# A change to a kernel

A Trainium2 kernel in raw Bass for eight cores. Each change is traced through the code before it is run; then its result is given, and at the end why.

## The inputs

The reference program's inputs, by name, type and shape, before any split over the cores:

~~~text
L0_attn_hidden_states: float32 [8, 2048, 1024]
L0_attn_Wq: float32 [256, 1024]
L0_attn_Wk: float32 [256, 1024]
L0_attn_Wv: float32 [1024, 1024]
L0_attn_Wo: float32 [1024, 1024]
L0_attn_g_weight: float32 [64]
L0_ffn_W1: float32 [4096, 1024]
L0_ffn_b1: float32 [4096]
L0_ffn_W2: float32 [1024, 4096]
L0_ffn_b2: float32 [1024]
~~~

## The kernel

This version passes the check below.

~~~python
import contextlib
import math
import numpy as np
import concourse.bass as bass
import concourse.mybir as mybir
from concourse.bass_utils import run_bass_kernel_spmd
F32 = mybir.dt.float32
BF16 = mybir.dt.bfloat16
AF = mybir.ActivationFunctionType
ALU = mybir.AluOpType
AX = mybir.AxisListType.X
T = 2048
D = 1024
E = 64
FF = 4096
NT = 16
KD = 8
NI = 32
NJ = 32
SC = 1.0 / math.sqrt(32.0)
BI = 4.0 / math.sqrt(32.0)
KB = 1024
SBUF_BASE = 16512
EMPTIED_BY = {"q": "D", "k": "D", "qk": "D", "qg": "A", "qv": "A", "s": "A",
              "vk": "A", "v": "A", "kx": "A", "q2": "A", "vv": "A", "v1": "A", "t": "A",
              "wo": "D", "th": "D"}
TH_SLOT = 26
TH2_J = 20
def ln_tiles(i):
    if i == 0:
        return (5,)
    if i == 1:
        return (6, 7)
    return (i + 6,) if i <= 9 else ()
def turned_first(i):
    return (i + 4,) if i in (1, 2) else (i + 5,) if 3 <= i <= 10 else ()
def turned_late(i):
    return {0: (4,), 2: (7,)}.get(i, ())
def own_unit(n):
    if 16 <= n < 28:
        return ("kx", n)
    return ("v", n) if n % 16 == 15 else ("vk", n)
def side_unit(i):
    B, ph = i // 4, i % 4
    if i < 16:
        base = 16 + 4 * (B - 1)
        if ph == 2:
            return ("qk", B + 1)
        if ph == 3:
            return ("qv" if B else "qg", B + 1)
        if B:
            return (("vv", base), ("v1", base + 2))[ph]
    elif B < 7 and ph in (1, 2):
        return (("qk", "qg")[ph - 1], B + 1)
    return None
def side_value(B):
    return 16 + 4 * (B - 2) + 3
def value_unit(n):
    if not 16 <= n < 28:
        return own_unit(n)
    m, r = divmod(n - 16, 4)
    return (("vv", n), ("vv", n - 1), ("v1", n), ("qv", m + 2))[r]
def square_unit(B):
    return ("qv" if 2 <= B <= 4 else "qg", B)
N_FIRST = 18
N_SETUP = 27
def unit_table():
    order = [("q", 0), ("k", 0), ("qg", 0)]
    for i in range(NI):
        order += [("s", i)]
        if i == 0:
            order += [("vk", 0)]
        order += [("t", t) for t in turned_first(i)]
        if i + 1 < NI:
            order += [own_unit(i + 1)]
            if (i + 1) % 16:
                order += [("q2", i + 1)]
        order += [("t", t) for t in turned_late(i)]
        if i >= 19:
            order += [("wo", i - 3)]
        if side_unit(i) is not None:
            order += [side_unit(i)]
        if i == TH_SLOT:
            order += [("th", 0)]
    return order + [("wo", 29), ("wo", 30), ("wo", 31)]
UNITS = unit_table()
UID = {u: n for n, u in enumerate(UNITS)}
A_DONE = []
D_DONE = []
for _kind, _n in UNITS:
    A_DONE.append((A_DONE[-1] if A_DONE else 0) + (EMPTIED_BY[_kind] == "A"))
    D_DONE.append((D_DONE[-1] if D_DONE else 0) + (EMPTIED_BY[_kind] == "D"))
PAIR_NO = [(n - UID[("s", 31)]) % 2 for n in range(len(UNITS))]
assert PAIR_NO[UID[("wo", 28)]] == 1
PAIR_NO[UID[("wo", 29)]] = 1
PAIR_NO[UID[("wo", 30)]] = 0
PAIR_NO[UID[("wo", 31)]] = 2
LAST_ON_PAIR = [max([m for m in range(n) if PAIR_NO[m] == PAIR_NO[n]], default=None)
                for n in range(len(UNITS))]
LOADS = [("a1", n) for n in range(16)] + [("t1", n) for n in range(13)]
LOADS += [("t2", 0), ("t1", 13), ("t2", 1), ("t1", 14), ("t2", 2), ("t1", 15)]
LOADS += [("t2", n) for n in range(3, 16)]
LID = {x: n for n, x in enumerate(LOADS)}
STG = [n % 2 for n in range(len(LOADS))]
STG[LID[("t2", 14)]] = 1
STG[LID[("t2", 15)]] = 1
ORD = [STG[:n + 1].count(STG[n]) for n in range(len(LOADS))]
Q_BEFORE = {("a1", 2): 3, ("a1", 6): 4, ("a1", 9): 5, ("a1", 13): 6, ("t1", 1): 7}
T_PE = 4
A1_DVE = list(range(10, 16))
A1_ACT = list(range(16, 26))
def updates(i):
    return i + 1 if i < 15 else i
def pair_of(g):
    if g < 4:
        return ("SS", "ST", "ST", "W")[g]
    return ("SS", "ST", "W", "Y")[g % 4]
def build_program():
    nc = bass.Bass("TRN2", target_bir_lowering=False)
    x_d = nc.dram_tensor("x", [T, D], F32, kind="ExternalInput").ap()
    wqk_d = nc.dram_tensor("wqk", [2, 128, KD, 256], F32, kind="ExternalInput").ap()
    wv_d = nc.dram_tensor("wv", [2, KD, 128, 512], F32, kind="ExternalInput").ap()
    wo_d = nc.dram_tensor("wo", [KD, 2, 128, 512], F32, kind="ExternalInput").ap()
    g_d = nc.dram_tensor("g128", [128, 1], F32, kind="ExternalInput").ap()
    w1_d = nc.dram_tensor("w1r", [16, 4, 128, 512], F32, kind="ExternalInput").ap()
    b1_d = nc.dram_tensor("b1r", [128, 32], F32, kind="ExternalInput").ap()
    w2_d = nc.dram_tensor("w2r", [16, 4, 128, 512], F32, kind="ExternalInput").ap()
    b2_d = nc.dram_tensor("b2r", [1, D], F32, kind="ExternalInput").ap()
    out_d = nc.dram_tensor("out", [T, D], F32, kind="ExternalOutput").ap()
    res_scr = nc.dram_tensor("res_scr", [T, D], F32, kind="Internal").ap()
    def at(name, shape, dt, off_kb):
        return nc.alloc_sbuf_tensor_at(name, shape, dt,
                                       offset=SBUF_BASE + int(off_kb * KB))
    xnT = at("xnT", [128, NT, KD, 128], BF16, 0)
    stg = at("stg", [128, 2, 2048], F32, 32)
    consts = at("consts", [128, 384], F32, 204)
    b2bc = at("b2bc", [128, D], BF16, 205.5)
    w1t = at("w1t", [128, 6, KD, 128], BF16, 48)
    hT = at("hT", [128, NJ, T], BF16, 76)
    w2t = ([at(f"w2t{u}", [128, 4, 512], BF16, 60 + 4 * u) for u in range(4)]
           + [at("w2t4", [128, 4, 512], BF16, 52),
              at("w2t5", [128, 4, 512], BF16, 56),
              at("w2t6", [128, 4, 512], BF16, 48)]
           + [at(f"w2t{7 + u}", [128, 4, 512], BF16, 4 * u) for u in range(7)]
           + [at("w2t14", [128, 4, 512], BF16, 64)]
           + [at("w2t15", [128, 4, 512], BF16, 60)])
    stg2 = at("stg2", [128, 2, 2048], F32, 188)
    xs = at("xs", [128, 2, 512], F32, 28)
    res = at("res", [128, 2, 512], F32, 32)
    osb = at("osb", [128, 2, 512], F32, 36)
    rst = at("rst", [128, 2, D], F32, 68)
    wqk = at("wqk_sb", [128, 2, KD, 256], BF16, 76)
    wv = at("wv_sb", [128, 2, KD, 512], BF16, 84)
    xr = at("xr", [128, 4, D], F32, 60)
    xn_tm = at("xn_tm", [128, 2, D], BF16, 200)
    ident = at("ident", [128, 128], BF16, 196.25)
    hio = at("hio", [128, 8], F32, 48.25)
    htmp = at("htmp", [128, 8], F32, 48.5)
    hmask = at("hmask", [128, 8], F32, 48.75)
    wo = at("wo_sb", [128, KD, D], BF16, 100)
    yT = at("yT", [128, NT, KD, 128], BF16, 116)
    qblk = at("qblk", [128, 2, 8, 512], BF16, 148)
    qkT = at("qkT", [128, 2, 2, 512], BF16, 164)
    vk = at("vk", [128, 2, 1024], BF16, 168)
    v2 = at("v2", [128, 12, 512], BF16, 48)
    kf0 = at("kf0", [128, 2, 8, 8, 16], BF16, 172)
    kf1 = at("kf1", [128, 2, 2, 128], BF16, 176)
    qf0 = at("qf0", [128, 2, 8, 128], BF16, 177)
    Am = at("Am", [128, 2, 8, 128], BF16, 181)
    qf1 = at("qf1", [128, 2, 2, 512], BF16, 185)
    st0 = at("st0", [128, 512], BF16, 189)
    st1 = at("st1", [128, 2, 256], BF16, 190)
    ysq = at("ysq", [128, 512], BF16, 191)
    ytm = at("ytm", [128, 2, 512], BF16, 192)
    L0 = at("L0", [128, 8, 8, 16], BF16, 194)
    L1 = at("L1", [128, 8, 8], BF16, 196)
    KX = at("KX", [128, 8, 64], BF16, 196.5)
    tril = at("tril", [128, 128], BF16, 197.5)
    tril05 = at("tril05", [128, 128], BF16, 197.75)
    tio = at("tio", [128, 8, 16], F32, 198)
    Ix = at("Ix", [128, 8, 25], BF16, 198.5)
    Bh = at("Bh", [128, 8], F32, 199)
    mio = at("mio", [128, 2, 4], F32, 199.25)
    mtmp = at("mtmp", [128, 4], F32, 199.5)
    m1 = at("m1", [128, 2, 4], F32, 199.75)
    C_G, C_EPS, C_BI, C_Z, C_O, C_J = 0, 1, 2, 3, 4, 12
    C_S1, C_S2, C_TH, C_T1, C_T1N, C_T2, C_T2N = 5, 6, 7, 8, 9, 10, 11
    C_A1, C_A2 = 16, 32
    C_B1 = 48
    C_ST = 80
    C_MV = 104
    C_SD = 108
    C_RC = 110
    C_SS = 112
    C_SR = 128
    C_RI = 144
    C_ONES = 256
    def cc(col, n=1):
        return consts[:, col:col + n]
    nc.const_aps.register(F32, 0.0, cc(C_Z))
    nc.const_aps.register(F32, 1.0, cc(C_O))
    pSS = nc.alloc_psum_tensor("pSS", [128, 1024], F32)
    pST = nc.alloc_psum_tensor("pST", [128, 1024], F32)
    pY = nc.alloc_psum_tensor("pY", [128, 1024], F32)
    pW = nc.alloc_psum_tensor("pW", [128, 1024], F32)
    PAIR = {"SS": pSS, "ST": pST, "Y": pY, "W": pW}
    def out_bank(n):
        t = (pSS, pSS, pST, pST, pW, pW, pY, pY)[n % 8]
        return t[:, 512 * (n % 2):512 * (n % 2) + 512]
    def bank(key, half=0):
        t = (pSS, pW, pY)[PAIR_NO[UID[key]]]
        return t[:, 512 * half:512 * half + 512]
    def banks(key):
        return (pSS, pW, pY)[PAIR_NO[UID[key]]][:]
    ctx = contextlib.ExitStack()
    def S(name):
        return ctx.enter_context(nc.semaphore(name))
    class Ring:
        def __init__(self, name, k):
            self.s = [S(f"{name}{n}") for n in range(k)]
        def inc(self, dma, i):
            dma.then_inc(self.s[i % len(self.s)], 16)
        def wait_done(self, e, i):
            e.wait_ge(self.s[i % len(self.s)], 16 * (i // len(self.s) + 1))
    dC = S("dC"); dB2 = S("dB2"); dX = Ring("dX", 4); dA2 = Ring("dA2", 2)
    dQK = [S("dQK0"), S("dQK1")]; dV0 = [S("dV0a"), S("dV0b")]; dV1 = [S("dV1a"), S("dV1b")]; dWO = S("dWO")
    dQS = S("dQS"); dQP = S("dQP"); dQR = S("dQR"); dYT = Ring("dYT", 2); dXS = Ring("dXS", 2)
    dRS = Ring("dRS", 2); dRL = Ring("dRL", 2); dO = Ring("dO", 2)
    dL = [S("dL0"), S("dL1")]
    sIO = S("sIO"); sMS = S("sMS"); sSU = S("sSU")
    sLB = S("sLB"); sLA = S("sLA"); sLS = S("sLS"); sLR = S("sLR"); sXN = S("sXN")
    pWU = S("pWU"); pYD = S("pYD"); pU = S("pU"); pH = S("pH")
    pTH = S("pTH"); pO = S("pO"); pT = S("pT")
    aT = S("aT"); aW = S("aW"); aYS = S("aYS"); aRS = S("aRS"); aS0 = S("aS0")
    sA1 = S("sA1"); sA1D = S("sA1D"); sA2 = S("sA2"); aG = S("aG")
    dQM = S("dQM"); dMK = S("dMK"); dW = S("dW"); dKF = S("dKF"); dRD = S("dRD"); dRC = S("dRC")
    dNM = S("dNM"); dS1 = S("dS1"); sTR = S("sTR"); sTH = S("sTH"); sTC = S("sTC")
    sWOG = S("sWOG"); sT1 = S("sT1"); sT2 = S("sT2"); sTA = S("sTA")
    dRB = S("dRB"); dRX = S("dRX"); dOE = S("dOE")
    def load_done(e, key):
        n = LID[key]
        e.wait_ge(dL[STG[n]], 16 * ORD[n])
    def unit_filled(e, key):
        e.wait_ge(pWU, UID[key] + 1)
    def unit_emptied(e, key):
        if EMPTIED_BY[key[0]] == "A":
            e.wait_ge(aW, A_DONE[UID[key]])
        else:
            e.wait_ge(dW, D_DONE[UID[key]])
    def bank_free(e, key):
        m = LAST_ON_PAIR[UID[key]]
        if m is not None:
            unit_emptied(e, UNITS[m])
    def q_ready(e, B):
        unit_emptied(e, ("qk" if B else "q", B))
    def k_ready(e, B):
        unit_emptied(e, ("qk" if B else "k", B))
    TURN = (pW, pSS, pST, pY)
    def turned(e, t):
        if t < T_PE:
            e.wait_ge(aT, t + 1)
        else:
            unit_emptied(e, ("t", t))
    def values(n):
        return v2[:, n - 16, :] if 16 <= n < 28 else vk[:, n % 2, 0:512]
    def q_block(e, B, heads, done):
        q_ready(e, B)
        for h in heads:
            e.dma_start(out=qblk[16 * h:16 * h + 16, B % 2, h, :],
                        in_=qkT[16 * h:16 * h + 16, B % 2, 0, :]).then_inc(done, 16)
    def sync_stream(e):
        def x_in(t):
            dX.inc(e.dma_start(out=xr[:, t % 4, :],
                               in_=x_d[t * 128:(t + 1) * 128, :]), t)
        def x_next(t):
            e.wait_ge(sXN, t + 1)
            if t == 0:
                e.wait_ge(dQK[0], 16)
            elif t <= 2:
                e.wait_ge(dV0[t - 1], 16)
            if t + 4 < NT:
                x_in(t + 4)
        for t in range(4):
            x_in(t)
        e.dma_start(out=cc(C_G), in_=g_d).then_inc(dC, 16)
        e.dma_start(out=consts[:, C_B1:C_B1 + 32], in_=b1_d).then_inc(dC, 16)
        def q_raw(B):
            q_ready(e, B)
            for g in range(2):
                e.dma_start(out=qf1[64:128, B % 2, g, :],
                            in_=qkT[64 * g:64 * g + 64, B % 2, 0, :]).then_inc(dQR, 16)
        def y_out(i):
            e.wait_ge(dNM, i + 1)
            if i >= 2:
                dYT.wait_done(e, i - 2)
            dYT.inc(e.dma_start(
                out=yT[:, i % 16, 4 * (i // 16):4 * (i // 16) + 4, :],
                in_=ytm[:, i % 2, :].rearrange("p (b i) -> p b i", b=4, i=128),
                transpose=True), i)
        def res_out(c):
            unit_emptied(e, ("wo", 16 + c))
            dRS.inc(e.dma_start(out=res_scr[c * 128:(c + 1) * 128, :],
                                in_=rst[:, c % 2, :]), c)
        for t in range(3):
            x_next(t)
        e.wait_ge(sMS, 4)
        q_raw(0)
        for t in (3, 4):
            x_next(t)
        for i in range(NI):
            if i >= 1:
                y_out(i - 1)
            for t in ln_tiles(i):
                x_next(t)
            if side_unit(i) is not None and side_unit(i)[0] == "qk":
                q_block(e, i // 4 + 1, range(4), dQS)
                q_raw(i // 4 + 1)
            if i >= 19:
                res_out(i - 19)
        y_out(31)
        dYT.wait_done(e, 31)
        for n in range(16):
            if n < 3:
                res_out(13 + n)
            if n >= 2:
                e.wait_ge(sA2, n - 1)
            dA2.inc(e.dma_start(
                out=stg2[:, n % 2, :].rearrange("p (m f) -> p m f", m=4, f=512),
                in_=w2_d[n].rearrange("m p f -> p m f")), n)
        def res_in(n):
            t, dh = (n % 16), n // 16
            if n >= 2:
                e.wait_ge(dOE, n - 1)
            dRL.inc(e.dma_start(out=res[:, n % 2, :],
                                in_=res_scr[t * 128:(t + 1) * 128,
                                            dh * 512:(dh + 1) * 512]), n)
            if n >= 2:
                e.wait_ge(dRX, n - 1)
            dXS.inc(e.dma_start(out=xs[:, n % 2, :],
                                in_=x_d[t * 128:(t + 1) * 128,
                                        dh * 512:(dh + 1) * 512]), n)
        def final_out(n):
            t, dh = (n % 16), n // 16
            e.wait_ge(dOE, n + 1)
            dO.inc(e.dma_start(out=out_d[t * 128:(t + 1) * 128,
                                         dh * 512:(dh + 1) * 512],
                               in_=osb[:, n % 2, :]), n)
        e.wait_ge(sT2, 14)
        for c in (14, 15):
            dRS.wait_done(e, c)
        e.wait_ge(pH, 2 * NJ)
        res_in(0)
        res_in(1)
        for n in range(32):
            final_out(n)
            if n + 2 < 32:
                res_in(n + 2)
        for n in (30, 31):
            dO.wait_done(e, n)
    def gp_stream(e):
        e.iota(tio[:].rearrange("p a b -> p (a b)"), [[1, 128]], base=0,
               channel_multiplier=-1,
               allow_small_or_imprecise_dtypes=True).then_inc(sIO, 1)
        e.iota(hio[:], [[-16, 8]], base=0, channel_multiplier=1,
               allow_small_or_imprecise_dtypes=True).then_inc(sIO, 1)
        e.iota(mio[:, 0, :], [[-8, 4]], base=0, channel_multiplier=1,
               allow_small_or_imprecise_dtypes=True).then_inc(sIO, 1)
        e.iota(mio[:, 1, :], [[-16, 4]], base=-64, channel_multiplier=1,
               allow_small_or_imprecise_dtypes=True).then_inc(sIO, 1)
        e.wait_ge(sSU, N_FIRST)
        e.memset(m1[:], 0.0).then_inc(sMS, 1)
        e.memset(kf1[:].rearrange("p a g t -> p (a g t)"), 1.0).then_inc(sMS, 1)
        e.memset(qf1[:].rearrange("p a g t -> p (a g t)"), 1.0).then_inc(sMS, 1)
        e.memset(qblk[:, 1, :, :].rearrange("p h t -> p (h t)").bitcast(F32),
                 0.0).then_inc(sMS, 1)
        for t in range(3):
            dX.wait_done(e, t)
        e.dma_start(out=wqk[:, 0, :, :], in_=wqk_d[0]).then_inc(dQK[0], 16)
        dX.wait_done(e, 3)
        for n in range(2):
            e.dma_start(out=wv[:, 0, 4 * n:4 * n + 4, :],
                        in_=wv_d[0, 4 * n:4 * n + 4].rearrange("k p f -> p k f")
                        ).then_inc(dV0[n], 16)
        def slot(i):
            e.wait_ge(dMK, i + 1)
        for n in range(2):
            slot(n)
            e.dma_start(out=wv[:, 1, 4 * n:4 * n + 4, :],
                        in_=wv_d[1, 4 * n:4 * n + 4].rearrange("k p f -> p k f")
                        ).then_inc(dV1[n], 16)
        q_block(e, 1, range(4, 8), dQP)
        for n, i in enumerate((3, 4, 5, 7)):
            if i == 7:
                q_block(e, 2, range(4, 8), dQP)
            slot(i)
            e.dma_start(
                out=wo[:, 2 * n:2 * n + 2, :].rearrange("p k (h f) -> p (k h) f",
                                                        h=2, f=512),
                in_=wo_d[2 * n:2 * n + 2].rearrange("k h p f -> p (k h) f")
            ).then_inc(dWO, 16)
        slot(8)
        e.dma_start(out=wqk[:, 1, :, :], in_=wqk_d[1]).then_inc(dQK[1], 16)
        e.dma_start(out=b2bc[:], in_=b2_d.broadcast_to([128, D])).then_inc(dB2, 16)
        for n, (kind, u) in enumerate(LOADS):
            if (kind, u) in Q_BEFORE:
                q_block(e, Q_BEFORE[(kind, u)], range(4, 8), dQP)
            before = [m for m in range(n) if STG[m] == STG[n]]
            if before:
                was, wu = LOADS[before[-1]]
                if was == "a1" and wu < len(A1_DVE):
                    e.wait_ge(sA1D, wu + 1)
                elif was == "a1":
                    e.wait_ge(sA1, wu + 1 - len(A1_DVE))
                else:
                    e.wait_ge({"t1": sT1, "t2": sT2}[was], wu + 1)
            src = w1_d[u] if kind in ("a1", "t1") else w2_d[u]
            e.dma_start(out=stg[:, STG[n], :].rearrange("p (m f) -> p m f", m=4, f=512),
                        in_=src.rearrange("m p f -> p m f")).then_inc(dL[STG[n]], 16)
    def vec_stream(e):
        su = [0]
        def pub(ins):
            su[0] += 1
            ins.then_inc(sSU, 1)
        def fence():
            e.wait_ge(sSU, su[0])
        def ln_a(t):
            dX.wait_done(e, t)
            s6 = C_ST + 12 * (t % 2)
            e.bn_stats(cc(s6, 6), xr[:, t % 4, 0:512]).then_inc(sLB, 1)
            e.bn_stats(cc(s6 + 6, 6), xr[:, t % 4, 512:1024]).then_inc(sLB, 1)
            e.wait_ge(sLB, 2 * t + 2)
            e.bn_aggr(cc(C_MV + 2 * (t % 2), 2), cc(s6, 12)).then_inc(sLA, 1)
        def ln_b(t):
            e.wait_ge(sLS, t + 1)
            e.reciprocal(cc(C_RC + t % 2), cc(C_SD + t % 2)).then_inc(sLR, 1)
            if t >= T_PE + 2:
                unit_filled(e, ("t", t - 2))
            elif t >= 2:
                e.wait_ge(pT, t - 1)
            e.wait_ge(sLR, t + 1)
            e.tensor_scalar(xn_tm[:, t % 2, :], xr[:, t % 4, :],
                            cc(C_MV + 2 * (t % 2)), cc(C_RC + t % 2),
                            ALU.subtract, ALU.mult).then_inc(sXN, 1)
        pub(e.memset(cc(C_EPS), 1e-5))
        pub(e.memset(cc(C_BI), BI))
        pub(e.memset(cc(C_Z), 0.0))
        pub(e.memset(cc(C_O), 1.0))
        pub(e.memset(consts[:, C_ONES:C_ONES + 128], 1.0))
        e.wait_ge(sIO, 2)
        t2 = tio[:].rearrange("p a b -> p (a b)")
        pub(e.tensor_single_scalar(ident[:], t2, 0.0, ALU.is_equal))
        pub(e.tensor_single_scalar(Ix[:, :, 0:16], tio[:], 0.0, ALU.is_equal))
        pub(e.tensor_single_scalar(Ix[:, :, 16:25], tio[:, :, 0:9], 0.0,
                                   ALU.is_equal))
        pub(e.tensor_single_scalar(htmp[:], hio[:], 0.0, ALU.is_ge))
        pub(e.tensor_single_scalar(tril[:], t2, 0.0, ALU.is_ge))
        fence()
        pub(e.scalar_tensor_tensor(hmask[:], hio[:], 15.0, htmp[:], ALU.is_le,
                                   ALU.mult))
        pub(e.tensor_reduce(Bh[:], Ix[:, :, 0:16], AX, ALU.add))
        pub(e.tensor_copy(L0[:, :, 0, :], Ix[:, :, 0:16]))
        ixw = Ix[:, :, 1:17]
        window = bass.AP(ixw.tensor, ixw.offset,
                         [list(ixw.ap[0]), [25, 8], [1, 7], [1, 16]])
        pub(e.tensor_tensor(L0[:, :, 1:8, :],
                            Ix[:, :, 0:16].unsqueeze(2).broadcast_to([128, 8, 7, 16]),
                            window, ALU.add))
        pub(e.tensor_tensor(L1[:], Ix[:, :, 0:8], Ix[:, :, 8:16], ALU.add))
        pub(e.tensor_copy(KX[:, :, 0:24], Ix[:, :, 0:24]))
        pub(e.tensor_copy(KX[:, :, 24:48], Ix[:, :, 1:25]))
        fence()
        pub(e.scalar_tensor_tensor(KX[:, :, 48:64], Ix[:, :, 0:16], 2.0,
                                   Bh[:].unsqueeze(2).broadcast_to([128, 8, 16]),
                                   ALU.mult, ALU.subtract))
        assert su[0] == N_FIRST
        ln_a(0)
        ln_a(1)
        ln_b(0)
        ln_a(2)
        ln_b(1)
        ln_a(3)
        ln_b(2)
        ln_b(3)
        e.wait_ge(sIO, 4)
        e.wait_ge(sMS, 1)
        pub(e.tensor_scalar(mtmp[0:32], mio[0:32, 0, :], 0.0, 1.0 / 32, ALU.is_ge,
                            ALU.mult))
        pub(e.tensor_scalar(mtmp[32:64], mio[32:64, 0, :], 32.0, 1.0 / 32, ALU.is_ge,
                            ALU.mult))
        pub(e.tensor_scalar(mtmp[64:128], mio[64:128, 1, :], 0.0, 0.25, ALU.is_ge,
                            ALU.mult))
        fence()
        pub(e.scalar_tensor_tensor(m1[0:32, 0, :], mio[0:32, 0, :], 7.0, mtmp[0:32],
                                   ALU.is_le, ALU.mult))
        pub(e.scalar_tensor_tensor(m1[32:64, 1, :], mio[32:64, 0, :], 39.0,
                                   mtmp[32:64], ALU.is_le, ALU.mult))
        pub(e.scalar_tensor_tensor(
            m1[64:128, :, :], mio[64:128, 1, :].unsqueeze(1).broadcast_to([64, 2, 4]),
            15.0, mtmp[64:128].unsqueeze(1).broadcast_to([64, 2, 4]), ALU.is_le,
            ALU.mult))
        pub(e.memset(m1[32:33, 0, :], 1.0))
        pub(e.memset(m1[0:1, 1, :], 1.0))
        pub(e.tensor_scalar(tril05[:], t2, 0.0, 0.5, ALU.is_ge, ALU.mult))
        assert su[0] == N_SETUP
        def empty_first(kind, half):
            unit_filled(e, (kind, 0))
            e.tensor_copy(qkT[:, 0, half, :], bank((kind, 0))).then_inc(dW, 1)
        def empty_qk(B):
            unit_filled(e, ("qk", B))
            e.tensor_copy(qkT[:, B % 2, :, :].rearrange("p a t -> p (a t)"),
                          banks(("qk", B))).then_inc(dW, 1)
        def features_k(i):
            b = i % 2
            unit_emptied(e, own_unit(i))
            kx = vk[:, b, 512:1024].rearrange("p (h f) -> p h f", h=8, f=64)
            k16 = kx[:, :, 0:16]
            p0 = list(k16.ap[0])
            e.tensor_tensor(kf0[:, b, :, 0, :], k16, kx[:, :, 48:64], ALU.mult)
            e.tensor_tensor(
                kf0[:, b, :, 2:8:2, :],
                bass.AP(k16.tensor, k16.offset, [p0, [64, 8], [0, 3], [1, 16]]),
                bass.AP(k16.tensor, k16.offset + 2, [p0, [64, 8], [2, 3], [1, 16]]),
                ALU.mult)
            e.tensor_tensor(
                kf0[:, b, :, 1:8:2, :],
                bass.AP(k16.tensor, k16.offset, [p0, [64, 8], [0, 4], [1, 16]]),
                bass.AP(k16.tensor, k16.offset + 24, [p0, [64, 8], [2, 4], [1, 16]]),
                ALU.mult)
            o1 = kf1[:, b, :, :]
            q1 = list(o1.ap[0])
            e.tensor_tensor(
                bass.AP(o1.tensor, o1.offset, [q1, [160, 2], [8, 4], [1, 8]]),
                bass.AP(k16.tensor, k16.offset, [p0, [256, 2], [64, 4], [1, 8]]),
                bass.AP(k16.tensor, k16.offset + 8, [p0, [256, 2], [64, 4], [1, 8]]),
                ALU.mult)
            e.tensor_copy(
                bass.AP(o1.tensor, o1.offset + 64, [q1, [128, 2], [16, 4], [1, 16]]),
                bass.AP(k16.tensor, k16.offset, [p0, [256, 2], [64, 4], [1, 16]])
            ).then_inc(dKF, 1)
        def rms_and_scale(i):
            b = i % 2
            e.wait_ge(aRS, i + 1)
            ri = cc(C_RI + 8 * b, 8)
            e.reciprocal(ri, cc(C_SR + 8 * b, 8)).then_inc(dRC, 1)
            if i >= 2:
                dYT.wait_done(e, i - 2)
            e.wait_ge(dRC, i + 1)
            e.tensor_tensor(
                ytm[:, b, :].rearrange("p (h f) -> p h f", h=8, f=E),
                pY[:, 512 * b:512 * b + 512].rearrange("p (h f) -> p h f", h=8, f=E),
                ri.unsqueeze(2).broadcast_to([128, 8, E]), ALU.mult).then_inc(dNM, 1)
        def empty_wo(i):
            c = i - 16
            unit_filled(e, ("wo", i))
            if c >= 2:
                dRS.wait_done(e, c - 2)
            e.tensor_copy(rst[:, c % 2, :], banks(("wo", i))).then_inc(dW, 1)
        def abs_sum(key, col):
            load_done(e, key)
            e.tensor_reduce(cc(col), stg[:, STG[LID[key]], :], AX, ALU.add,
                            apply_absolute_value=True).then_inc(sA1D, 1)
        def abs_sum2(n):
            dA2.wait_done(e, n)
            e.tensor_reduce(cc(C_A2 + n), stg2[:, n % 2, :], AX, ALU.add,
                            apply_absolute_value=True).then_inc(sA2, 1)
        def threshold(src, n, col):
            e.tensor_scalar(cc(C_TH), src, 1.0 / (FF * D), 1e-8, ALU.mult,
                            ALU.max).then_inc(sTH, 1)
            e.wait_ge(sTH, n + 1)
            e.tensor_scalar(cc(col), cc(C_TH), 0.5, None, ALU.mult).then_inc(sTC, 1)
            e.tensor_scalar(cc(col + 1), cc(C_TH), -0.5, None,
                            ALU.mult).then_inc(sTC, 1)
            e.wait_ge(sTC, 2 * n + 2)
        tern = [0]
        def ternary(dst, key, col, done, part=slice(0, 2048)):
            load_done(e, key)
            src = stg[:, STG[LID[key]], part]
            dst = dst[:, part]
            e.tensor_single_scalar(dst, src, cc(col + 1), ALU.is_lt).then_inc(sTA, 1)
            tern[0] += 1
            e.wait_ge(sTA, tern[0])
            last = e.scalar_tensor_tensor(dst, src, cc(col), dst, ALU.is_gt,
                                          ALU.subtract)
            if part.stop == 2048:
                last.then_inc(done, 1)
        def ternary1(u, part=slice(0, 2048)):
            if u >= 3:
                e.wait_ge(pH, 4 * (u - 2))
            s = (2 * u) % 6
            ternary(w1t[:, s:s + 2, :, :].rearrange("p s k f -> p (s k f)"),
                    ("t1", u), C_T1, sT1, part)
        def ternary2(u):
            if u == 0:
                for c in (14, 15):
                    dRS.wait_done(e, c)
            if u >= 4:
                e.wait_ge(pH, {4: 56, 5: 60}.get(u, 64))
            if u >= 14:
                e.wait_ge(pO, 16)
            ternary(w2t[u][:].rearrange("p j f -> p (j f)"), ("t2", u), C_T2, sT2)
        empty_first("q", 0)
        q_ready(e, 0)
        for h in range(8):
            e.tensor_scalar(qblk[:, 0, h, :], qkT[:, 0, 0, :], hmask[:, h:h + 1], None,
                            ALU.mult).then_inc(dQM, 1)
        empty_first("k", 1)
        ln_a(4)
        e.wait_ge(sMS, 2)
        for i in range(NI):
            B = i // 4
            b = i % 2
            unit_emptied(e, ("s", i))
            e.tensor_tensor(Am[:, b, :, :], Am[:, b, :, :],
                            tril[:].unsqueeze(1).broadcast_to([128, 8, 128]),
                            ALU.mult).then_inc(dMK, 1)
            if i == 0:
                ln_b(4)
                features_k(0)
            for t in ln_tiles(i)[:1]:
                ln_a(t)
            if i >= 1:
                rms_and_scale(i - 1)
            if (i + 1) % 16 < 15 and i + 1 < NI:
                features_k(i + 1)
            for t in ln_tiles(i)[:1]:
                ln_b(t)
            if i % 16 < 15:
                e.wait_ge(pU, updates(i))
                e.tensor_tensor(
                    st1[:].rearrange("p g (j f) -> p g j f", j=4, f=E),
                    pST[:, 512:1024].rearrange("p (g j f) -> p g j f", g=2, j=4, f=E),
                    m1[:].unsqueeze(3).broadcast_to([128, 2, 4, E]),
                    ALU.mult).then_inc(dS1, 1)
            if i >= 19:
                empty_wo(i - 3)
            if side_unit(i) is not None and side_unit(i)[0] == "qk":
                empty_qk(B + 1)
            if i in A1_DVE:
                n = A1_DVE.index(i)
                abs_sum(("a1", n), C_A1 + n)
            e.wait_ge(aYS, i + 1)
            e.tensor_reduce(cc(C_SS + 8 * b, 8),
                            ysq[:].rearrange("p (h f) -> p h f", h=8, f=E),
                            AX, ALU.add).then_inc(dRD, 1)
            for t in ln_tiles(i)[1:]:
                ln_a(t)
                ln_b(t)
            if i in (16, 17):
                e.wait_ge(dWO, 64)
                e.wait_ge(dC, 32)
                for k in range(4 * (i - 16), 4 * (i - 16) + 4):
                    e.tensor_scalar(wo[:, k, :], wo[:, k, :], cc(C_G), None,
                                    ALU.mult).then_inc(sWOG, 1)
            if i == TH_SLOT - 1:
                e.wait_ge(sA1, len(A1_ACT))
                e.wait_ge(sA1D, len(A1_DVE))
                e.tensor_reduce(cc(C_S1), cc(C_A1, 16), AX, ALU.add).then_inc(sTR, 1)
            if i == TH_SLOT:
                unit_filled(e, ("th", 0))
                e.tensor_copy(cc(C_S1), bank(("th", 0))[:, 0:1]).then_inc(dW, 1)
                unit_emptied(e, ("th", 0))
                threshold(cc(C_S1), 0, C_T1)
            if i in (28, 29):
                ternary1(0, slice(1024 * (i - 28), 1024 * (i - 27)))
            if i in (30, 31):
                ternary1(1, slice(1024 * (i - 30), 1024 * (i - 29)))
        rms_and_scale(31)
        for i in (29, 30, 31):
            empty_wo(i)
        ternary1(2)
        for u in range(3, 11):
            ternary1(u)
            abs_sum2(2 * (u - 3))
            abs_sum2(2 * (u - 3) + 1)
        ternary1(11)
        e.wait_ge(sA2, 16)
        e.tensor_reduce(cc(C_S2), cc(C_A2, 16), AX, ALU.add).then_inc(sTR, 1)
        e.wait_ge(pTH, 1)
        threshold(PAIR[pair_of(2 * TH2_J)][:, 0:1], 1, C_T2)
        ternary1(12)
        ternary2(0)
        ternary1(13)
        ternary2(1)
        ternary1(14)
        ternary2(2)
        ternary1(15)
        for u in range(3, 14):
            ternary2(u)
        e.wait_ge(dB2, 16)
        for n in range(32):
            dh = n // 16
            if n == 16:
                ternary2(14)
                ternary2(15)
            dRL.wait_done(e, n)
            e.tensor_tensor(res[:, n % 2, :], res[:, n % 2, :],
                            b2bc[:, dh * 512:dh * 512 + 512], ALU.add).then_inc(dRB, 1)
            dXS.wait_done(e, n)
            e.wait_ge(dRB, n + 1)
            e.tensor_tensor(res[:, n % 2, :], res[:, n % 2, :], xs[:, n % 2, :],
                            ALU.add).then_inc(dRX, 1)
            e.wait_ge(pO, n + 1)
            if n >= 2:
                dO.wait_done(e, n - 2)
            e.wait_ge(dRX, n + 1)
            e.tensor_tensor(osb[:, n % 2, :], out_bank(n), res[:, n % 2, :],
                            ALU.add).then_inc(dOE, 1)
    def sca_stream(e):
        e.wait_ge(sSU, 4)
        e.activation(cc(C_J), cc(C_Z), AF.Sqrt)
        def ln_sqrt(t):
            e.wait_ge(sLA, t + 1)
            e.activation(cc(C_SD + t % 2), cc(C_MV + 2 * (t % 2) + 1), AF.Sqrt,
                         bias=cc(C_EPS)).then_inc(sLS, 1)
        def empty_own(n):
            key = own_unit(n)
            unit_filled(e, key)
            if key[0] == "vk":
                ins = e.copy(vk[:, n % 2, :], banks(key))
            elif key[0] == "v":
                ins = e.copy(vk[:, n % 2, 0:512], bank(key))
            else:
                ins = e.copy(vk[:, n % 2, 512:1024], bank(key))
            ins.then_inc(aW, 1)
        def empty_turned(t):
            unit_filled(e, ("t", t))
            e.copy(xnT[:, t, :, :].rearrange("p k f -> p (k f)"),
                   banks(("t", t))).then_inc(aW, 1)
        def features_q(n):
            unit_filled(e, ("q2", n))
            e.activation(qf0[:, n % 2, :, :].rearrange("p h f -> p (h f)"),
                         banks(("q2", n)), AF.Square).then_inc(aW, 1)
        def empty_side(key):
            kind, n = key
            unit_filled(e, key)
            if kind == "vv":
                ins = e.copy(v2[:, n - 16:n - 14, :].rearrange("p c f -> p (c f)"),
                             banks(key))
            elif kind == "v1":
                ins = e.copy(v2[:, n - 16, :], bank(key))
            else:
                e.activation(qf1[0:32, n % 2, 0, :], bank(key)[0:32, :], AF.Square)
                ins = e.activation(qf1[32:64, n % 2, 1, :], bank(key)[32:64, :],
                                   AF.Square)
                if kind == "qv":
                    ins = e.copy(values(side_value(n)), bank(key, 1))
            ins.then_inc(aW, 1)
        def rms_sqrt(i):
            e.wait_ge(dRD, i + 1)
            e.activation(cc(C_SR + 8 * (i % 2), 8), cc(C_SS + 8 * (i % 2), 8), AF.Sqrt,
                         scale=1.0 / E, bias=cc(C_EPS)).then_inc(aRS, 1)
        def abs_sum(key, col, done):
            load_done(e, key)
            buf = stg[:, STG[LID[key]], :]
            e.activation(buf, buf, AF.Abs, accum_out=cc(col)).then_inc(done, 1)
        def turn_out(t):
            e.wait_ge(pT, t + 1)
            e.copy(xnT[:, t, :, :].rearrange("p k f -> p (k f)"),
                   TURN[t][:]).then_inc(aT, 1)
        ln_sqrt(0)
        for t in range(1, 4):
            ln_sqrt(t)
            turn_out(t - 1)
        turn_out(3)
        e.wait_ge(sMS, 3)
        empty_side(("qg", 0))
        for i in range(NI):
            b = i % 2
            unit_filled(e, ("s", i))
            e.activation(Am[:, b, :, :].rearrange("p h f -> p (h f)"),
                         banks(("s", i)), AF.Square, bias=cc(C_BI),
                         scale=SC).then_inc(aW, 1)
            if i == 0:
                ln_sqrt(4)
                empty_own(0)
            for t in turned_first(i):
                empty_turned(t)
            if i >= 1:
                rms_sqrt(i - 1)
            if i + 1 < NI:
                empty_own(i + 1)
            for t in ln_tiles(i)[:1]:
                ln_sqrt(t)
            if i % 16 < 15:
                e.wait_ge(pU, updates(i))
                e.mul(st0[:], pST[:, 0:512], 1.0 / 32).then_inc(aS0, 1)
            if (i + 1) % 16 and i + 1 < NI:
                features_q(i + 1)
            for t in turned_late(i):
                empty_turned(t)
            if i in A1_ACT:
                n = len(A1_DVE) + A1_ACT.index(i)
                abs_sum(("a1", n), C_A1 + n, sA1)
            e.wait_ge(pYD, i + 1)
            e.activation(ysq[:], pY[:, 512 * b:512 * b + 512],
                         AF.Square).then_inc(aYS, 1)
            if side_unit(i) is not None and side_unit(i)[0] != "qk":
                empty_side(side_unit(i))
            for t in ln_tiles(i)[1:]:
                ln_sqrt(t)
        rms_sqrt(31)
        e.wait_ge(dC, 32)
        for j in range(NJ):
            for p in range(2):
                g = 2 * j + p
                e.wait_ge(pH, g + 1)
                e.activation(hT[:, j, 1024 * p:1024 * p + 1024], PAIR[pair_of(g)][:],
                             AF.Gelu, bias=cc(C_B1 + j)).then_inc(aG, 1)
    def ten_stream(e):
        def proj_q_or_k(dst, B, o):
            hf, t0 = B // 4, 4 * (B % 4)
            for kd in range(KD):
                mm = e.matmul(dst, wqk[:, hf, kd, o:o + 128],
                              xnT[:, t0:t0 + 4, kd, :],
                              start=(kd == 0), stop=(kd == KD - 1))
            return mm
        def proj_v(dst, n):
            hf, c = n // 16, n % 16
            for sem in (dV0, dV1)[hf]:
                e.wait_ge(sem, 16)
            turned(e, c)
            for kd in range(KD):
                mm = e.matmul(dst, xnT[:, c, kd, :], wv[:, hf, kd, :],
                              start=(kd == 0), stop=(kd == KD - 1))
            return mm
        def own(n):
            key = own_unit(n)
            B, c4 = n // 4, n % 4
            bank_free(e, key)
            if key[0] != "kx":
                mm = proj_v(bank(key), n)
            if key[0] != "v":
                k_ready(e, B)
                mm = e.matmul(bank(key, 1 if key[0] == "vk" else 0),
                              qkT[:, B % 2, 1, 128 * c4:128 * c4 + 128],
                              KX[:].rearrange("p h f -> p (h f)"),
                              start=True, stop=True)
            mm.then_inc(pWU, 1)
        def spread_q(n):
            key = ("q2", n)
            B, c4 = n // 4, n % 4
            bank_free(e, key)
            q_ready(e, B)
            for h in range(8):
                mm = e.matmul(banks(key)[:, 128 * h:128 * h + 128],
                              L0[:, h, :, :].rearrange("p o i -> p (o i)"),
                              qkT[:, B % 2, 0, 128 * c4:128 * c4 + 128],
                              start=True, stop=True)
            mm.then_inc(pWU, 1)
        def turn(dst, t):
            e.wait_ge(sXN, t + 1)
            for kd in range(KD):
                mm = e.matmul(dst[:, 128 * kd:128 * kd + 128],
                              xn_tm[:, t % 2, 128 * kd:128 * kd + 128], ident[:],
                              start=True, stop=True)
            return mm
        def turn_unit(t):
            bank_free(e, ("t", t))
            turn(banks(("t", t)), t).then_inc(pWU, 1)
        def first(kind, o):
            key = (kind, 0)
            if kind == "q":
                e.wait_ge(dQK[0], 16)
                for t in range(4):
                    turned(e, t)
            proj_q_or_k(bank(key), 0, o).then_inc(pWU, 1)
        def side(key):
            kind, n = key
            bank_free(e, key)
            if kind == "qk":
                if n == 4:
                    e.wait_ge(dQK[1], 16)
                for t in range(4 * (n % 4), 4 * (n % 4) + 4):
                    turned(e, t)
                proj_q_or_k(bank(key, 0), n, 0)
                mm = proj_q_or_k(bank(key, 1), n, 128)
            elif kind == "vv":
                proj_v(bank(key, 0), n)
                mm = proj_v(bank(key, 1), n + 1)
            elif kind == "v1":
                mm = proj_v(bank(key), n)
            else:
                q_ready(e, n)
                mm = e.matmul(bank(key)[0:64, :], L1[:].rearrange("p h i -> p (h i)"),
                              qkT[:, n % 2, 0, :], start=True, stop=True)
                if kind == "qv":
                    mm = proj_v(bank(key, 1), side_value(n))
            mm.then_inc(pWU, 1)
        def scores(i):
            B, c4 = i // 4, i % 4
            key = ("s", i)
            bank_free(e, key)
            if c4 == 0:
                if B == 0:
                    e.wait_ge(dQM, 8)
                else:
                    e.wait_ge(dQS, 64 * B)
                    e.wait_ge(dQP, 64 * B)
                k_ready(e, B)
            for n in range(2):
                mm = e.matmul(bank(key, n),
                              qkT[:, B % 2, 1, 128 * c4:128 * c4 + 128],
                              qblk[:, B % 2, 4 * n:4 * n + 4,
                                   128 * c4:128 * c4 + 128],
                              start=True, stop=True)
            mm.then_inc(pWU, 1)
        def y_before(i):
            b, B, c4 = i % 2, i // 4, i % 4
            yb = pY[:, 512 * b:512 * b + 512]
            if i >= 2:
                e.wait_ge(dNM, i - 1)
            unit_emptied(e, value_unit(i))
            e.matmul(yb, tril05[:], values(i), start=True, stop=False,
                     skip_group_check=True)
            if i % 16 == 0:
                return
            unit_emptied(e, ("q2", i))
            if c4 == 0 or i % 16 == 1:
                unit_emptied(e, square_unit(B))
                e.wait_ge(dQR, 32 * (B + 1))
            e.wait_ge(aS0, updates(i - 1))
            e.wait_ge(dS1, updates(i - 1))
            for g in range(2):
                e.matmul(yb[:, 256 * g:256 * g + 256],
                         qf1[:, B % 2, g, 128 * c4:128 * c4 + 128],
                         st1[:, g, :], start=False, stop=False,
                         skip_group_check=True)
            for h in range(8):
                e.matmul(yb[:, E * h:E * h + E], qf0[:, b, h, :],
                         st0[:, E * h:E * h + E], start=False, stop=False,
                         skip_group_check=True)
        def y_within(i):
            b = i % 2
            yb = pY[:, 512 * b:512 * b + 512]
            e.wait_ge(dMK, i + 1)
            for h in range(8):
                mm = e.matmul(yb[:, E * h:E * h + E], Am[:, b, h, :],
                              values(i)[:, E * h:E * h + E], start=False, stop=True,
                              skip_group_check=True)
            mm.then_inc(pYD, 1)
        def update(i):
            b = i % 2
            first = i % 16 == 0
            e.wait_ge(dKF, updates(i))
            for h in range(8):
                e.matmul(pST[:, E * h:E * h + E],
                         kf0[:, b, h, :, :].rearrange("p o i -> p (o i)"),
                         values(i)[:, E * h:E * h + E], start=(first and h == 0),
                         stop=True, skip_group_check=True)
            for g in range(2):
                mm = e.matmul(pST[:, 512 + 256 * g:768 + 256 * g], kf1[:, b, g, :],
                              values(i)[:, 256 * g:256 * g + 256],
                              start=(first and g == 0), stop=True,
                              skip_group_check=True)
            mm.then_inc(pU, 1)
        def proj_out(i):
            key = ("wo", i)
            c = i - 16
            if i == 30:
                e.wait_ge(aG, 1)
            elif i == 31:
                e.wait_ge(dNM, 32)
            else:
                bank_free(e, key)
            dYT.wait_done(e, i)
            e.wait_ge(sWOG, KD)
            for dh in range(2):
                for k in range(KD):
                    mm = e.matmul(bank(key, dh), yT[:, c, k, :],
                                  wo[:, k, 512 * dh:512 * dh + 512],
                                  start=(k == 0), stop=(k == KD - 1))
            mm.then_inc(pWU, 1)
        e.wait_ge(sSU, N_FIRST)
        for t in range(T_PE):
            turn(TURN[t][:], t).then_inc(pT, 1)
        first("q", 0)
        first("k", 128)
        side(("qg", 0))
        for i in range(NI):
            more = i + 1 < NI
            scores(i)
            if i == 0:
                own(0)
                own(1)
                e.wait_ge(sSU, N_SETUP)
            for t in turned_first(i):
                turn_unit(t)
            y_before(i)
            if more and i:
                own(i + 1)
            if i % 16 < 15:
                update(i)
            if (i + 1) % 16 and more:
                spread_q(i + 1)
            for t in turned_late(i):
                turn_unit(t)
            y_within(i)
            if i >= 19:
                proj_out(i - 3)
            if side_unit(i) is not None:
                side(side_unit(i))
            if i == TH_SLOT:
                bank_free(e, ("th", 0))
                e.wait_ge(sTR, 1)
                e.matmul(bank(("th", 0))[:, 0:1], consts[:, C_ONES:C_ONES + 128],
                         cc(C_S1), start=True, stop=True).then_inc(pWU, 1)
        def up(j):
            e.wait_ge(sT1, j // 2 + 1)
            for p in range(2):
                g = 2 * j + p
                if g == 0:
                    unit_emptied(e, ("s", 31))
                elif g == 2:
                    e.wait_ge(aG, 2)
                elif g in (3, 4, 7):
                    unit_emptied(e, ("wo", {3: 29, 4: 30, 7: 31}[g]))
                elif g >= 5:
                    e.wait_ge(aG, g - (2 if g < 7 else 3))
                ps = PAIR[pair_of(g)]
                if j == TH2_J and p == 0:
                    e.wait_ge(sTR, 2)
                    e.matmul(ps[:, 0:1], consts[:, C_ONES:C_ONES + 128], cc(C_S2),
                             start=True, stop=True).then_inc(pTH, 1)
                    e.wait_ge(sTH, 2)
                for half in range(2):
                    tb = 2 * p + half
                    for kd in range(KD):
                        mm = e.matmul(ps[:, 512 * half:512 * half + 512],
                                      w1t[:, j % 6, kd, :],
                                      xnT[:, 4 * tb:4 * tb + 4, kd, :],
                                      start=(kd == 0), stop=(kd == KD - 1))
                mm.then_inc(pH, 1)
        up(0)
        proj_out(29)
        proj_out(30)
        up(1)
        proj_out(31)
        for j in range(2, NJ):
            up(j)
        def down_free(n):
            if n < 8:
                e.wait_ge(aG, 61 + n // 2)
            else:
                e.wait_ge(dOE, n - 7)
        def down(n, j):
            t, dh = n % 16, n // 16
            return e.matmul(out_bank(n), hT[:, j, 128 * t:128 * t + 128],
                            w2t[8 * dh + j // 4][:, j % 4, :],
                            start=(j == 0), stop=(j == NJ - 1))
        for dh in range(2):
            n0 = 16 * dh
            for j in range(NJ):
                if j % 4 == 0:
                    e.wait_ge(sT2, 8 * dh + j // 4 + 1)
                for n in range(n0, n0 + 8):
                    if j == 0:
                        down_free(n)
                    mm = down(n, j)
                    if j == NJ - 1:
                        mm.then_inc(pO, 1)
            for n in range(n0 + 8, n0 + 16):
                down_free(n)
                for j in range(NJ):
                    mm = down(n, j)
                mm.then_inc(pO, 1)
    with ctx:
        with nc.Block() as block:
            block.sync(sync_stream)
            block.tensor(ten_stream)
            block.vector(vec_stream)
            block.scalar(sca_stream)
            block.gpsimd(gp_stream)
    return nc
def kernel(L0_attn_hidden_states, L0_attn_Wq, L0_attn_Wk, L0_attn_Wv,
           L0_attn_Wo, L0_attn_g_weight, L0_ffn_W1, L0_ffn_b1, L0_ffn_W2,
           L0_ffn_b2):
    def f32(a):
        return np.asarray(a, dtype=np.float32)
    def packed(a):
        return np.ascontiguousarray(a)
    x = packed(f32(L0_attn_hidden_states))
    wq = f32(L0_attn_Wq).T.reshape(KD, 128, 2, 128)
    wk = f32(L0_attn_Wk).T.reshape(KD, 128, 2, 128)
    wqk = packed(np.concatenate([wq, wk], axis=3).transpose(2, 1, 0, 3))
    wv = packed(f32(L0_attn_Wv).T.reshape(KD, 128, 2, 512).transpose(2, 0, 1, 3))
    wo = packed(f32(L0_attn_Wo).T.reshape(KD, 128, 2, 512).transpose(0, 2, 1, 3))
    g128 = packed(np.tile(f32(L0_attn_g_weight), 2).reshape(128, 1))
    w1r = packed(f32(L0_ffn_W1).T.reshape(KD, 128, 16, 2, 128)
                 .transpose(2, 1, 3, 0, 4).reshape(16, 128, 4, 512)
                 .transpose(0, 2, 1, 3))
    b1r = packed(f32(L0_ffn_b1).reshape(32, 128).T)
    w2r = packed(f32(L0_ffn_W2).T.reshape(8, 4, 128, 2, 512)
                 .transpose(3, 0, 2, 1, 4).reshape(16, 128, 4, 512)
                 .transpose(0, 2, 1, 3))
    b2r = packed(f32(L0_ffn_b2).reshape(1, D))
    nc = build_program()
    shared = {"wqk": wqk, "wv": wv, "wo": wo, "g128": g128, "w1r": w1r,
              "b1r": b1r, "w2r": w2r, "b2r": b2r}
    in_maps = [dict(shared, x=packed(x[c])) for c in range(8)]
    res = run_bass_kernel_spmd(nc, in_maps, core_ids=list(range(8)))
    out = np.stack([np.asarray(r["out"], dtype=np.float32)
                    for r in res.results], axis=0)
    return out
~~~

## The check

Each version is built for the chip and then run in the instruction-level simulator with its race detector on. The run must end, and the outputs must be finite and agree with the reference within bounds. A version can fail by a data race, a semaphore race, a deadlock, NaN or inf, wrong values, a read of memory that it has not written, or a refusal by the build. The simulator fills memory that was never written with NaN and refuses most reads of bytes that still belong to an earlier tile.

## Change 1, to the kernel above

~~~diff
--- before.py
+++ after.py
@@ -973,6 +973,11 @@
         e.wait_ge(sSU, N_FIRST)
         for t in range(T_PE):
             turn(TURN[t][:], t).then_inc(pT, 1)
+            if t == 3:
+                e.wait_ge(aT, 3)
+            for _ in range((5, 5, 2, 2)[t]):
+                e.matmul((pY, pST)[t // 3][:, 0:512], ident[:], xn_tm[:, t % 2, 0:512],
+                         start=True, stop=True)
         first("q", 0)
         first("k", 128)
         side(("qg", 0))
~~~

### Trace

1. The diff has one hunk, in `ten_stream`, inside `for t in range(T_PE)`. After each `turn(TURN[t][:], t).then_inc(pT, 1)` it adds:
   - at t = 3 only, `e.wait_ge(aT, 3)`;
   - 5, 5, 2, 2 matmuls for t = 0, 1, 2, 3, with stationary `ident[:]` and moving `xn_tm[:, t % 2, 0:512]`. They write `pY[:, 0:512]` for t = 0, 1, 2 (t//3 = 0) and `pST[:, 0:512]` for t = 3. No increment is attached to any of them.

2. Legality. `ident` is BF16 [128,128], the moving operand is BF16 [128,512], and the output is 512 fp32, which is 2048 bytes, one bank. Each matmul has start and stop true, so each is a closed group. `ident` is written before `N_FIRST`, and `e.wait_ge(sSU, N_FIRST)` precedes the loop. The first 512 columns of `xn_tm[:, t % 2]` are written by `ln_b(t)`, which increments sXN, and `turn` waits for `sXN` at t+1 earlier on the same queue. No unwritten read arises.

3. Do the pY writes hit a reader? `TURN = (pW, pSS, pST, pY)`, so during t = 0..2 ScalarE reads pW, pSS and pST; pY has no reader until `turn_out(3)`, which waits for pT at 4. `turn(3)` overwrites all eight 128-column pieces of pY after the added matmuls. The Trainium skill page on TensorE states that MATMULs start and complete in program order, so the overwrite stands. No collision on pY.

4. Do the t = 3 writes to pST meet `turn_out(2)`, which reads pST? That copy increments aT to 3, and `e.wait_ge(aT, 3)` precedes the writes. Can that wait block for ever? `turn_out(2)` needs pT at 3, already issued and attached to `turn(2)`. ScalarE first needs `ln_sqrt(3)`, whose sLA reaches 4 after `ln_a(3)`. VectorE reaches that without anything from the added matmuls. The wait is met. The first later use of pST is `update(0)`, whose matmuls start with `first and h == 0` and `first and g == 0`, clearing the banks' `has_written` bits, so that the old data is overwritten. Closed.

5. Who overwrites `xn_tm` while the added matmuls read it? The slot is t % 2, so `ln_b(2)` rewrites slot 0 and `ln_b(3)` rewrites slot 1. For t = 2 the guard is
   `elif t >= 2: e.wait_ge(pT, t - 1)`, that is pT ≥ 1.
   pT becomes 1 when the last matmul of `turn(0)` completes. The five added matmuls reading `xn_tm[:, 0, 0:512]` come after that increment, so pT ≥ 1 says nothing about them.

6. Does another path order `ln_b(2)` behind those five? Its remaining waits are sLS ≥ 3 and sLR ≥ 3. sLS = 3 comes from `ln_sqrt(2)`, which on ScalarE follows `turn_out(0)`. That copy waits only for pT ≥ 1. The DMA waits for dX come from loads into `xr`, which does not touch the added reads. The next TensorE signal is pT = 2, from `turn(1)`; neither `ln_b(2)` nor its predecessors wait for it. So VectorE may write slot 0 while TensorE still reads it.

7. The same test for t = 1: `ln_b(3)` waits for pT ≥ 2 and sLS ≥ 4; `ln_sqrt(3)` follows `turn_out(1)`, which waits for pT ≥ 2. The five added reads of `xn_tm[:, 1, 0:512]` follow pT = 2. The next signal is pT = 3 and is not awaited. This is a second unordered read and write pair.

8. For t = 2, slot 0 is next written by `ln_b(4)`, guarded by pT ≥ 3, which alone would be too weak. However, VectorE has by then run `empty_first("q", 0)`, which waits for pWU from `first("q", 0)`, later than every added matmul on TensorE. The order is transitive and holds. For t = 3, slot 1 is next written by `ln_b(5)`, later still; it closes the same way.

9. Values: the products in pY are overwritten by `turn(3)`, and those in pST by the matmuls of `update(0)`. Even a torn read would affect only discarded numbers. The fault is therefore the unordered access itself and not the output.

10. Forecast: the PSUM side and the progress of the queues hold up. The added reads at t = 0 and t = 1 lie beyond the pT increments that release their `xn_tm` slots, so the race detector should report VectorE's `ln_b(2)` write against TensorE's reads of slot 0 first. The remaining doubt is whether the detector judges by ordering or by actual overlap in time.

Verdict before the run: it fails with a data race (chance of passing: 10 in 100).

### Result

The version failed with a data race.

~~~text
RaceCondition: Single-core race (core 0)
WRITE(xn_tm_73) without proper synchronization with prior op READ(xn_tm_73) which is PE instruction #13, but this WRITE is only synchronized with PE instructions through #8.
Prior Instruction I-571 :  PE Matmult out=[dt.float32@pY_set:[[1024, 128], [1, 512]]] in=[dt.bfloat16@xn_tm_73_set:[[2048, 128], [1, 512]], dt.bfloat16@ident_74_set:[[128, 128], [1, 128]]] start_tensor_calc=True stop_tensor_calc=True tile_size=(128, 128) tile_position=(0, 0) 
Current Instruction I-5466 : DVE TensorScalarPtr out=[dt.bfloat16@xn_tm_73_set:[[2048, 128], [1, 1024]]] in=[dt.float32@xr_72_set+2048:[[4096, 128], [1, 1024]], dt.float32@consts_45_set+104:[[384, 128], [1, 1]], dt.float32@consts_45_set+110:[[384, 128], [1, 1]]] op0=AluOpType.subtract reverse0=False op1=AluOpType.mult reverse1=False apply_transpose=False is_tensor_scalar_addr=False is_scalar_tensor_tensor=False is_tensor_tensor_scan=False negate_second_output=False  update:S[sXN]++1
  F
~~~

## Trying a fix

Step 5 found this fault, step 7 its twin. The PE read #13 of `xn_tm` is the fifth added matmul; the DVE write is ordered only through #8, the last of `turn(0)`. The filler needs a source that is never rewritten this early: `KX`.

~~~diff
--- before.py
+++ after.py
@@ -977,5 +977,6 @@
                 e.wait_ge(aT, 3)
             for _ in range((5, 5, 2, 2)[t]):
-                e.matmul((pY, pST)[t // 3][:, 0:512], ident[:], xn_tm[:, t % 2, 0:512],
+                e.matmul((pY, pST)[t // 3][:, 0:512], ident[:],
+                         KX[:].rearrange("p h f -> p (h f)"),
                          start=True, stop=True)
         first("q", 0)
~~~

All 512 BF16 columns of `KX` are written before `sSU` reaches `N_FIRST`, and its bytes are reused only by the much later `stg2` loads. The added reads therefore leave `xn_tm`, and `pT` again covers every read of it. Counts, output widths and space stay the same. The remaining risk is a hidden objection to the filler's PSUM writes, although `turn(3)` overwrites those in `pY` and the wait on `aT` guards `pST`. Chance of passing: 95 in 100.

The patched version passed the check.

The pass confirms that reading `KX` removes both `xn_tm` pairs and that the wait on `aT` is met; the patched version was not run on a chip. It cures the fault for the check, gives up only `xn_tm` as the filler's source, and adds no order. "Reused only by the much later `stg2` loads" was too narrow: `hT`, which lies at 76 to 204 KB, covers the bytes of `KX` as well, and the Gelu writes of `hT[:, 30, ...]` reuse them, also long after the added reads. "`pT` again covers every read of it" holds for t < 4; later turns release slots through `pWU`. Moving the `pT` increment to the last added matmul was another place, not run.

## Why change 1 failed

The rule is the message's: one engine's write must be synchronized with another engine's earlier read of the same bytes, and a count covers only what stands at or before the instruction that carries it. Before the change, `turn(TURN[t][:], t).then_inc(pT, 1)` put the increment on the last reader of the slot, so the wait of `ln_b` covered every read. By the code, a chip's results would not be harmed: a torn read, at t = 0 or t = 1, feeds only pY numbers that `turn(3)` overwrites (not run).

On a chip. Only the checker objects to this; by the code and the pages no harm to the result on a chip follows (not run).

The trace in hindsight. The forecast was right. Steps 5 and 6 decided it and hold. The doubt in step 10, whether the detector "judges by ordering or by actual overlap in time", is settled as far as the message goes: it speaks of missing synchronization. The second pair, in step 7, was not in the message, which reports one pair; the patched version lacks it, because its added matmuls no longer read `xn_tm`. Step 4's progress argument for `e.wait_ge(aT, 3)` is supported by the patched version, which keeps that wait and ends.

To carry over. When matmuls that read a reused buffer are added behind the instruction whose increment frees that buffer, check whether the next writer waits, directly or through other engines, for an increment carried by the last of the new reads or by a later matmul or drain on TensorE; discarded results do not exempt the read from the race check.
